# DLRM tower: the eleventh 1000-row table moved from the gather path to the one-hot path, with PSUM bank lists and engine schedules redrawn

A Trainium2 kernel in raw Bass, reviewed for correctness before it was run.

## The reference

~~~python
import numpy as np
import jax
import jax.numpy as jnp
def _softmax(x, axis=-1):
    return jax.nn.softmax(x, axis=axis)
def _gelu(x):
    return jax.nn.gelu(x, approximate=True)
def _silu(x):
    return jax.nn.silu(x)
def _sigmoid(x):
    return jax.nn.sigmoid(x)
def _layernorm(x, axis=-1, eps=1e-05):
    m = jnp.mean(x, axis=axis, keepdims=True)
    v = jnp.var(x, axis=axis, keepdims=True)
    return (x - m) / jnp.sqrt(v + eps)
def _scatter_add(tgt, idx, src, axis=0):
    return tgt.at[idx].add(src)
def _segment_sum(src, seg, n):
    return jax.ops.segment_sum(src, seg, n)
kernel_name = 'mk_dlrm_tower_d1_rec_r8_0f5ca0'
def setup_inputs(seed: int=0):
    np.random.seed(seed)
    _w = jnp.asarray
    def _rec_inputs():
        import jax
        import jax.numpy as jnp
        _tk = jax.random.key(seed)
        ids = jnp.stack([jax.random.randint(jax.random.fold_in(_tk, 200 + f), (512,), 0, v, jnp.int32) for f, v in enumerate([125000, 12500, 1000, 1250, 12500, 1000, 1000, 12500, 1250, 1000, 1250, 1000, 1000, 1000, 1250, 12500, 12500, 1000, 1250, 1250, 12500, 12500, 1000, 1000, 12500, 1000])], axis=1)
        tbl_0 = 0.05 * jax.random.normal(jax.random.fold_in(_tk, 500 + 0), (125000, 128), jnp.float32)
        tbl_1 = 0.05 * jax.random.normal(jax.random.fold_in(_tk, 500 + 1), (12500, 128), jnp.float32)
        tbl_2 = 0.05 * jax.random.normal(jax.random.fold_in(_tk, 500 + 2), (1000, 128), jnp.float32)
        tbl_3 = 0.05 * jax.random.normal(jax.random.fold_in(_tk, 500 + 3), (1250, 128), jnp.float32)
        tbl_4 = 0.05 * jax.random.normal(jax.random.fold_in(_tk, 500 + 4), (12500, 128), jnp.float32)
        tbl_5 = 0.05 * jax.random.normal(jax.random.fold_in(_tk, 500 + 5), (1000, 128), jnp.float32)
        tbl_6 = 0.05 * jax.random.normal(jax.random.fold_in(_tk, 500 + 6), (1000, 128), jnp.float32)
        tbl_7 = 0.05 * jax.random.normal(jax.random.fold_in(_tk, 500 + 7), (12500, 128), jnp.float32)
        tbl_8 = 0.05 * jax.random.normal(jax.random.fold_in(_tk, 500 + 8), (1250, 128), jnp.float32)
        tbl_9 = 0.05 * jax.random.normal(jax.random.fold_in(_tk, 500 + 9), (1000, 128), jnp.float32)
        tbl_10 = 0.05 * jax.random.normal(jax.random.fold_in(_tk, 500 + 10), (1250, 128), jnp.float32)
        tbl_11 = 0.05 * jax.random.normal(jax.random.fold_in(_tk, 500 + 11), (1000, 128), jnp.float32)
        tbl_12 = 0.05 * jax.random.normal(jax.random.fold_in(_tk, 500 + 12), (1000, 128), jnp.float32)
        tbl_13 = 0.05 * jax.random.normal(jax.random.fold_in(_tk, 500 + 13), (1000, 128), jnp.float32)
        tbl_14 = 0.05 * jax.random.normal(jax.random.fold_in(_tk, 500 + 14), (1250, 128), jnp.float32)
        tbl_15 = 0.05 * jax.random.normal(jax.random.fold_in(_tk, 500 + 15), (12500, 128), jnp.float32)
        tbl_16 = 0.05 * jax.random.normal(jax.random.fold_in(_tk, 500 + 16), (12500, 128), jnp.float32)
        tbl_17 = 0.05 * jax.random.normal(jax.random.fold_in(_tk, 500 + 17), (1000, 128), jnp.float32)
        tbl_18 = 0.05 * jax.random.normal(jax.random.fold_in(_tk, 500 + 18), (1250, 128), jnp.float32)
        tbl_19 = 0.05 * jax.random.normal(jax.random.fold_in(_tk, 500 + 19), (1250, 128), jnp.float32)
        tbl_20 = 0.05 * jax.random.normal(jax.random.fold_in(_tk, 500 + 20), (12500, 128), jnp.float32)
        tbl_21 = 0.05 * jax.random.normal(jax.random.fold_in(_tk, 500 + 21), (12500, 128), jnp.float32)
        tbl_22 = 0.05 * jax.random.normal(jax.random.fold_in(_tk, 500 + 22), (1000, 128), jnp.float32)
        tbl_23 = 0.05 * jax.random.normal(jax.random.fold_in(_tk, 500 + 23), (1000, 128), jnp.float32)
        tbl_24 = 0.05 * jax.random.normal(jax.random.fold_in(_tk, 500 + 24), (12500, 128), jnp.float32)
        tbl_25 = 0.05 * jax.random.normal(jax.random.fold_in(_tk, 500 + 25), (1000, 128), jnp.float32)
        _rk = jax.random.fold_in(_tk, 7)
        r_dense_features = -0.000520686 + 1.00062 * jax.random.normal(jax.random.fold_in(_rk, 101), (512, 128), jnp.float32)
        W_top1 = 0.0405887 * jax.random.normal(jax.random.fold_in(_tk, 801), (607, 512), jnp.float32)
        W_top2 = 0.0441942 * jax.random.normal(jax.random.fold_in(_tk, 802), (512, 256), jnp.float32)
        W_top3 = 0.0625 * jax.random.normal(jax.random.fold_in(_tk, 803), (256, 1), jnp.float32)
        b_top1 = jnp.zeros((512,), jnp.float32)
        b_top2 = jnp.zeros((256,), jnp.float32)
        return (r_dense_features, ids, tbl_0, tbl_1, tbl_2, tbl_3, tbl_4, tbl_5, tbl_6, tbl_7, tbl_8, tbl_9, tbl_10, tbl_11, tbl_12, tbl_13, tbl_14, tbl_15, tbl_16, tbl_17, tbl_18, tbl_19, tbl_20, tbl_21, tbl_22, tbl_23, tbl_24, tbl_25, W_top1, b_top1, W_top2, b_top2, W_top3)
    r_dense_features, ids, tbl_0, tbl_1, tbl_2, tbl_3, tbl_4, tbl_5, tbl_6, tbl_7, tbl_8, tbl_9, tbl_10, tbl_11, tbl_12, tbl_13, tbl_14, tbl_15, tbl_16, tbl_17, tbl_18, tbl_19, tbl_20, tbl_21, tbl_22, tbl_23, tbl_24, tbl_25, W_top1, b_top1, W_top2, b_top2, W_top3 = _rec_inputs()
    def _L0_rec_setup():
        import jax, jax.numpy as jnp
        import numpy as np
        B, F, D = (2048, 26, 128)
        key = jax.random.key(seed)
        k1, k2 = jax.random.split(key)
        dense_features = jax.random.normal(k1, (B, D), dtype=jnp.float32)
        sparse_values = jax.random.normal(k2, (B, F, D), dtype=jnp.float32)
        return {'dense_features': dense_features, 'sparse_values': sparse_values}
    _L0_rec_all = _L0_rec_setup()
    _L0_rec_in = {k: v for k, v in _L0_rec_all.items() if k in ()}
    del _L0_rec_all
    return {'r_dense_features': r_dense_features, 'ids': ids, 'tbl_0': tbl_0, 'tbl_1': tbl_1, 'tbl_2': tbl_2, 'tbl_3': tbl_3, 'tbl_4': tbl_4, 'tbl_5': tbl_5, 'tbl_6': tbl_6, 'tbl_7': tbl_7, 'tbl_8': tbl_8, 'tbl_9': tbl_9, 'tbl_10': tbl_10, 'tbl_11': tbl_11, 'tbl_12': tbl_12, 'tbl_13': tbl_13, 'tbl_14': tbl_14, 'tbl_15': tbl_15, 'tbl_16': tbl_16, 'tbl_17': tbl_17, 'tbl_18': tbl_18, 'tbl_19': tbl_19, 'tbl_20': tbl_20, 'tbl_21': tbl_21, 'tbl_22': tbl_22, 'tbl_23': tbl_23, 'tbl_24': tbl_24, 'tbl_25': tbl_25, 'W_top1': W_top1, 'b_top1': b_top1, 'W_top2': W_top2, 'b_top2': b_top2, 'W_top3': W_top3}
def reference(r_dense_features, ids, tbl_0, tbl_1, tbl_2, tbl_3, tbl_4, tbl_5, tbl_6, tbl_7, tbl_8, tbl_9, tbl_10, tbl_11, tbl_12, tbl_13, tbl_14, tbl_15, tbl_16, tbl_17, tbl_18, tbl_19, tbl_20, tbl_21, tbl_22, tbl_23, tbl_24, tbl_25, W_top1, b_top1, W_top2, b_top2, W_top3):
    import jax
    import jax.numpy as jnp
    def _L0_rec_ref(dense_features, sparse_values):
        import jax, jax.numpy as jnp
        import numpy as np
        B, F, D = (2048, 26, 128)
        sd = jnp.einsum('bfd,bd->bf', sparse_values, dense_features)
        ss = jnp.einsum('bfd,bgd->bfg', sparse_values, sparse_values)
        iu, ju = jnp.triu_indices(F, k=1)
        pairs = ss[:, iu, ju]
        return jnp.concatenate([dense_features, sd, pairs], axis=1)
    e = jnp.stack([tbl_0[ids[:, 0]], tbl_1[ids[:, 1]], tbl_2[ids[:, 2]], tbl_3[ids[:, 3]], tbl_4[ids[:, 4]], tbl_5[ids[:, 5]], tbl_6[ids[:, 6]], tbl_7[ids[:, 7]], tbl_8[ids[:, 8]], tbl_9[ids[:, 9]], tbl_10[ids[:, 10]], tbl_11[ids[:, 11]], tbl_12[ids[:, 12]], tbl_13[ids[:, 13]], tbl_14[ids[:, 14]], tbl_15[ids[:, 15]], tbl_16[ids[:, 16]], tbl_17[ids[:, 17]], tbl_18[ids[:, 18]], tbl_19[ids[:, 19]], tbl_20[ids[:, 20]], tbl_21[ids[:, 21]], tbl_22[ids[:, 22]], tbl_23[ids[:, 23]], tbl_24[ids[:, 24]], tbl_25[ids[:, 25]]], axis=1)
    z = _L0_rec_ref(r_dense_features, e)
    z = z.reshape(z.shape[0], -1)
    h = jnp.concatenate([z, r_dense_features], axis=1)
    h = jnp.maximum(h @ W_top1 + b_top1, 0.0)
    h = jnp.maximum(h @ W_top2 + b_top2, 0.0)
    y = h @ W_top3
    return y
_drawn_inputs = setup_inputs
def setup_inputs(seed=0):
    import zlib
    import numpy as np
    out = dict(_drawn_inputs(seed))
    spreads = {'b_top1': (0.0, 0.1), 'b_top2': (0.0, 0.1)}
    factors = {}
    for name, (base, spread) in spreads.items():
        noise = np.random.default_rng([zlib.crc32(name.encode()), seed]).standard_normal(out[name].shape)
        drawn = base * np.exp(spread * noise) if base else spread * noise
        out[name] = jnp.asarray(drawn.astype(out[name].dtype))
    for name, factor in factors.items():
        out[name] = (out[name] * factor).astype(out[name].dtype)
    return out
~~~

## The kernel before

This version passed the check below.

~~~python
from contextlib import ExitStack
import concourse.bass as bass
from concourse import mybir
from concourse.alu_op_type import AluOpType as ALU
P = 128
B = 512
ROWS = [125000, 12500, 1000, 1250, 12500, 1000, 1000, 12500, 1250, 1000, 1250, 1000, 1000, 1000,
        1250, 12500, 12500, 1000, 1250, 1250, 12500, 12500, 1000, 1000, 12500, 1000]
F = len(ROWS)
D = 128
H1, H2 = 512, 256
BT = B // P
SEL_ROWS = 1000
SEL = [f for f in range(F) if ROWS[f] == SEL_ROWS][:10]
GAT = [f for f in range(F) if f not in SEL]
NS, NG = len(SEL), len(GAT)
SK = 8
SP = SEL_ROWS // SK
SPLIT = SP // 16 * 16
AK = 1
VK = SK - AK
OH = 8
PICKS = 5
LK = 2
OA = 2
PB = 3
TB = 3
VP = 32
NV = F + 1
COLS = 28
DENSE_AT, SEL_AT, GAT_AT = 0, 1, 1 + NS
VECTOR_OF = [0] + [1 + f for f in SEL] + [1 + f for f in GAT]
TWICE = VP - NV
QV = 4
GROUPS = [(t, a, min(NG, a + QV)) for t in range(BT) for a in range(0, NG, QV)]
GROUPS_OF = [[n for n, group in enumerate(GROUPS) if group[0] == t] for t in range(BT)]
GP = P // 4
NEAR, RUN, FAR = 19, 13, 8
FAR_FIRST = (NEAR * VP - 2, NEAR * VP + NEAR + 1)
PAIRS = NEAR * RUN + 2 * FAR * FAR
KC = 3
CR = PAIRS // KC
KH = H1 // P
MH = H2 // P
BANK = 512
TR, GRAM = 0, 6
Z_BANK, H1_BANKS, H2_BANK = 2, (4, 5), 3
LAST = BT - 1
WARM, PAD, PAD_LAST = 0, 0, 12
SEL_GROUPS = ((0, 3), (3, 6), (6, 8), (8, 10))
SEL_BANKS = ((5, 6, 7), (2, 3, 4))
GROUP_AT = [j for j, (a, b) in enumerate(SEL_GROUPS) for _ in range(a, b)]
IDS_AT = (2, 3, 4, 0, 1, 2, 3, 4, 2, 3)
IDS_BEHIND = {5: 0, 6: 1, 7: 2, 8: 5, 9: 6}
def dlrm_tower(nc, x, ids, ids_sel, tables, w_pairs, w_dense, w2, small, y):
    fp32 = mybir.dt.float32
    fp32r = mybir.dt.float32r
    u32 = mybir.dt.uint32
    i32 = mybir.dt.int32
    ACT = mybir.ActivationFunctionType
    with ExitStack() as ctx:
        def sb(name, shape, dt=fp32):
            return ctx.enter_context(nc.sbuf_tensor(name, shape, dt))
        def sem(name):
            return ctx.enter_context(nc.semaphore(name))
        ids_sb = sb("ids_sb", [P, BT, F], u32)
        ids_raw = sb("ids_raw", [NS, B], i32)
        ids_f = sb("ids_f", [P, B], fp32r)
        pick = sb("pick", [P, NS, SP], fp32r)
        ids_all = sb("ids_all", [P, NS, B], mybir.dt.float16)
        x_sb = sb("x_sb", [P, B])
        emb = sb("emb", [P, BT, NG, D])
        row_int = sb("row_int", [P, SK], i32)
        row_no = sb("row_no", [P, SK])
        row_neg = sb("row_neg", [P, SK])
        part = sb("part", [P, PB, SK * D])
        table_hi = sb("table_hi", [P, TB, SK, D], fp32r)
        table_lo = sb("table_lo", [P, TB, SK, D], fp32r)
        onehot = sb("onehot", [P, OH, B], fp32r)
        onehot_a = sb("onehot_a", [P, OA, B], fp32r)
        vecs = sb("vecs", [P, B, VP])
        gram = sb("gram", [P, 2, COLS * VP])
        picked = sb("picked", [P, PAIRS])
        pairs = sb("pairs", [P, 2, KC, P])
        wp = sb("wp", [P, KC, H1])
        wd = sb("wd", [P, H1])
        w2_sb = sb("w2_sb", [P, KH, H2])
        small_sb = sb("small_sb", [P, KH + 2 * MH])
        h1 = sb("h1", [P, 2, KH, P])
        h2 = sb("h2", [P, 2, MH, P])
        y_sb = sb("y_sb", [1, B])
        ident = sb("ident", [P, P])
        zeros = sb("zeros", [P, B], mybir.dt.bfloat16)
        ps = ctx.enter_context(nc.psum_tensor("ps", [P, 8 * BANK], fp32))
        def bank(b, n=1):
            return ps[:, b * BANK:(b + n) * BANK]
        def sel_bank(n):
            return SEL_BANKS[GROUP_AT[n] % 2][n - SEL_GROUPS[GROUP_AT[n]][0]]
        wd_two = part[:, NS % PB, :].rearrange("p (a n) -> p a n", a=2)
        b1_sb = small_sb[:, 0:KH]
        b2_sb = small_sb[:, KH:KH + MH]
        w3_sb = small_sb[:, KH + MH:KH + 2 * MH]
        ids_in = sem("ids_in")
        ids_sel_in = sem("ids_sel_in")
        x_in = sem("x_in")
        first_part_in = [sem(f"first_part_in{i}") for i in range(2)]
        part_in = [sem(f"part_in{i}") for i in range(PB)]
        weights_in = sem("weights_in")
        emb_in = [sem(f"emb_in{n}") for n in range(len(GROUPS))]
        ident_step = sem("ident_step")
        first_pick_ready = sem("first_pick_ready")
        pick_ready = sem("pick_ready")
        zeros_ready = sem("zeros_ready")
        ids_f_ready = sem("ids_f_ready")
        row_int_ready = sem("row_int_ready")
        row_no_ready = sem("row_no_ready")
        row_neg_ready = sem("row_neg_ready")
        wd_ready = sem("wd_ready")
        ids_spread = sem("ids_spread")
        ids_kept = sem("ids_kept")
        hi_ready = sem("hi_ready")
        lo_ready = sem("lo_ready")
        onehot_ready = sem("onehot_ready")
        distance_ready = sem("distance_ready")
        onehot_a_ready = sem("onehot_a_ready")
        onehot_used = sem("onehot_used")
        sel_kept = sem("sel_kept")
        dense_kept = sem("dense_kept")
        twice_kept = sem("twice_kept")
        quad_transposed = sem("quad_transposed")
        quad_kept = sem("quad_kept")
        gram_done = sem("gram_done")
        gram_kept = sem("gram_kept")
        picked_ready = sem("picked_ready")
        last_far_ready = sem("last_far_ready")
        pairs_done = sem("pairs_done")
        pairs_kept = sem("pairs_kept")
        h1_done = sem("h1_done")
        h1_kept_act = sem("h1_kept_act")
        h1_kept_dve = sem("h1_kept_dve")
        h2_done = sem("h2_done")
        h2_kept_act = sem("h2_kept_act")
        h2_kept_dve = sem("h2_kept_dve")
        y_done = sem("y_done")
        y_kept = sem("y_kept")
        y_out = sem("y_out")
        def dve_onehot_use(c):
            return c // VK * SK + c % VK + 1
        def act_onehot_use(c):
            return c // AK * SK + VK + c % AK + 1
        def parts_landed(n):
            return 32 * (n // PB + (n % PB > 0))
        def splits(n):
            return n + 2
        def lo_splits(n, k=SK - 1):
            return n * (SK // LK) + k // LK + 1
        def h1_place(t, n):
            if t == LAST and n == KH - 1:
                return bank(TR)[:, 0:P]
            return bank(H1_BANKS[n // 2])[:, n % 2 * P:(n % 2 + 1) * P]
        def h2_place(t, m):
            if m == 0:
                return bank(H2_BANK)[:, 0:P]
            return bank(GRAM + 1)[:, 0:P] if t == LAST else bank(H1_BANKS[1])[:, 2 * P:3 * P]
        def last_pairs_place(k):
            return bank(GRAM if k else Z_BANK)[0:CR, k * P:(k + 1) * P]
        HALF = (slice(0, SK // 2), slice(SK // 2, SK))
        def part_rows(n):
            return part[0:SP, n % PB, :].rearrange("p (k d) -> p k d", k=SK)
        block = ctx.enter_context(nc.Block())
        @block.sync
        def _(sp):
            def load_rows(n, ks, loaded):
                src = tables[SEL[n]].rearrange("(p k) d -> p k d", k=SK)
                dst = part[:, n % PB, :].rearrange("p (k d) -> p k d", k=SK)
                for rows in (slice(0, SPLIT), slice(SPLIT, SP)):
                    sp.dma_start(dst[rows, ks, :], src[rows, ks, :]).then_inc(loaded, 16)
            def load_table(n):
                if n >= PB:
                    sp.wait_ge(hi_ready, splits(n - PB))
                    sp.wait_ge(lo_ready, lo_splits(n - PB))
                load_rows(n, slice(0, SK), part_in[n % PB])
            sp.dma_start(ids_sb[:, :, :], ids).then_inc(ids_in, 16)
            sp.dma_start(ids_raw[:, :], ids_sel).then_inc(ids_sel_in, 16)
            load_rows(0, HALF[0], first_part_in[0])
            load_rows(0, HALF[1], first_part_in[1])
            for n in range(1, 5):
                load_table(n)
            sp.dma_start(x_sb[:, :], x).then_inc(x_in, 16)
            for n in range(5, NS):
                load_table(n)
            sp.dma_start(wp[:, :, :], w_pairs.rearrange("k p n -> p k n")).then_inc(weights_in, 16)
            sp.wait_ge(hi_ready, splits(NS - PB))
            sp.wait_ge(lo_ready, lo_splits(NS - PB))
            sp.dma_start(wd_two, w_dense.rearrange("a p n -> p a n")).then_inc(weights_in, 16)
            sp.dma_start(w2_sb[:, :, :], w2.rearrange("(k p) n -> p k n", p=P)).then_inc(weights_in, 16)
            sp.dma_start(small_sb[:, :], small).then_inc(weights_in, 16)
            for t in range(BT):
                sp.wait_ge(y_kept, t + 1)
                sp.dma_start(y[t * P:(t + 1) * P, :].rearrange("n a -> a n"),
                             y_sb[:, t * P:(t + 1) * P]).then_inc(y_out, 16)
            sp.wait_ge(y_out, 16 * BT)
        @block.gpsimd
        def _(pool):
            pool.iota(row_int[:, :], pattern=[[1, SK]], base=0, channel_multiplier=SK).then_inc(row_int_ready, 1)
            pool.memset(ident[:, :], 0.0).then_inc(ident_step, 1)
            pool.wait_ge(ident_step, 1)
            pool.affine_select(out=ident[:, :], in_=ident[:, :], compare_op=ALU.not_equal, fill=1.0,
                               base=0, pattern=[[-1, P]], channel_multiplier=1).then_inc(ident_step, 1)
            pool.wait_ge(ids_in, 16)
            for n, (t, a, b) in enumerate(GROUPS):
                for i in range(a, b):
                    pool.indirect_dma_start(
                        out=emb[:, t, i, :], out_offset=None, in_=tables[GAT[i]],
                        in_offset=bass.IndirectOffsetOnAxis(ap=ids_sb[:, t, GAT[i]:GAT[i] + 1], axis=0),
                    ).then_inc(emb_in[n], 16)
        @block.tensor
        def _(pe):
            def spread_ids(n):
                if n == 0:
                    pe.wait_ge(ids_f_ready, 1)
                    pe.wait_ge(first_pick_ready, 1)
                if n == PICKS:
                    pe.wait_ge(pick_ready, 1)
                if n in IDS_BEHIND:
                    pe.wait_ge(ids_kept, IDS_BEHIND[n] + 1)
                nc.tensor.matmul(bank(IDS_AT[n])[0:SP, :], pick[0:NS, n, :], ids_f[0:NS, :],
                                 start=True, stop=True).then_inc(ids_spread, 1)
            def select(n):
                j = GROUP_AT[n]
                if n:
                    pe.wait_ge(lo_ready, lo_splits(n))
                if n == SEL_GROUPS[1][0]:
                    pe.wait_ge(ids_kept, NS)
                if j >= 2:
                    pe.wait_ge(sel_kept, j - 1)
                for k in range(SK):
                    if k % LK == 0 and n == 0:
                        pe.wait_ge(lo_ready, lo_splits(n, k))
                    if k < VK:
                        pe.wait_ge(onehot_ready, n * VK + k + 1)
                        hot = onehot[0:SP, (n * VK + k) % OH, :]
                    else:
                        c = n * AK + k - VK
                        pe.wait_ge(onehot_a_ready, c + 1)
                        hot = onehot_a[0:SP, c % OA, :]
                    out = bank(sel_bank(n))
                    nc.tensor.matmul(out, table_hi[0:SP, n % TB, k, :], hot, start=(k == 0), stop=False)
                    nc.tensor.matmul(out, table_lo[0:SP, n % TB, k, :], hot,
                                     start=False, stop=(k == SK - 1)).then_inc(onehot_used, 1)
            def transpose_quad(n):
                t, a, b = GROUPS[n]
                if n == 0:
                    pe.wait_ge(ident_step, 2)
                pe.wait_ge(emb_in[n], 16 * (b - a))
                if n >= 2:
                    pe.wait_ge(quad_kept, n - 1)
                for i in range(b - a):
                    last = nc.tensor.transpose(bank(TR + n % 2)[:, i * P:(i + 1) * P], emb[:, t, a + i, :], ident[:, :])
                last.then_inc(quad_transposed, 1)
            def gram_half(t, half):
                if half == 0:
                    pe.wait_ge(quad_kept, GROUPS_OF[t][-1] + 1)
                    if t == 0:
                        pe.wait_ge(twice_kept, 1)
                        pe.wait_ge(sel_kept, len(SEL_GROUPS))
                    else:
                        pe.wait_ge(gram_kept, 2 * t)
                for g in range(half * GP // 2, (half + 1) * GP // 2):
                    for s in range(4):
                        c = t * P + s * GP + g
                        last = nc.tensor.matmul(
                            ps[s * VP:(s + 1) * VP, GRAM * BANK + g * VP:GRAM * BANK + g * VP + COLS],
                            vecs[:, c, :], vecs[:, c, 0:COLS], start=True, stop=True)
                if half:
                    last.then_inc(gram_done, 1)
            def transpose_pairs(t):
                pe.wait_ge(picked_ready, 3 * (t + 1))
                if t:
                    pe.wait_ge(pairs_kept, t)
                for k in range(KC):
                    last = nc.tensor.transpose(bank(Z_BANK)[0:CR, k * P:(k + 1) * P],
                                               picked[:, k * CR:(k + 1) * CR], ident[:, :])
                last.then_inc(pairs_done, 1)
            def layer1_dense(t):
                if t == 0:
                    pe.wait_ge(sel_kept, len(SEL_GROUPS) - 1)
                    pe.wait_ge(x_in, 16)
                    pe.wait_ge(weights_in, 64)
                    pe.wait_ge(wd_ready, 1)
                else:
                    pe.wait_ge(h1_kept_act, KH // 2 * t)
                    pe.wait_ge(h1_kept_dve, KH // 2 * t)
                    pe.wait_ge(h2_kept_dve, t)
                if t == LAST:
                    pe.wait_ge(quad_kept, len(GROUPS) - 1)
                for n in range(KH):
                    nc.tensor.matmul(h1_place(t, n), wd[:, n * P:(n + 1) * P], x_sb[:, t * P:(t + 1) * P],
                                     start=(n % 2 == 0 or t == LAST and n == KH - 1), stop=False)
            def keep_warm(n, rows=P, cols=B, free=Z_BANK):
                for _ in range(n):
                    nc.tensor.matmul(bank(free)[0:rows, 0:cols], zeros[:, 0:rows], zeros[:, 0:cols],
                                     start=True, stop=True)
            def transpose_last_pairs(part):
                t = LAST
                if part == 0:
                    pe.wait_ge(picked_ready, 3 * t + 1)
                    pe.wait_ge(pairs_kept, t)
                else:
                    pe.wait_ge(last_far_ready, 2)
                for k in range(1) if part == 0 else range(1, KC):
                    last = nc.tensor.transpose(last_pairs_place(k), picked[:, k * CR:(k + 1) * CR], ident[:, :])
                last.then_inc(pairs_done, 1)
            def last_layer1_pairs(part):
                t = LAST
                pe.wait_ge(pairs_kept, t + 1 + part)
                for n in range(KH):
                    for k in range(1) if part == 0 else range(1, KC):
                        last = nc.tensor.matmul(h1_place(t, n), wp[0:CR, k, n * P:(n + 1) * P], pairs[0:CR, t % 2, k, :],
                                                start=False, stop=(k == KC - 1 and n > 0))
                    if part and n:
                        last.then_inc(h1_done, 1)
            def layer1_pairs(t, half):
                pe.wait_ge(pairs_kept, t + 1)
                for n in range(half * KH // 2, (half + 1) * KH // 2):
                    for k in range(KC):
                        last = nc.tensor.matmul(h1_place(t, n), wp[0:CR, k, n * P:(n + 1) * P], pairs[0:CR, t % 2, k, :],
                                                start=False, stop=(k == KC - 1 and n % 2 == 1))
                    if n % 2:
                        last.then_inc(h1_done, 1)
            def layer2(t):
                pe.wait_ge(h1_kept_act, KH // 2 * (t + 1))
                pe.wait_ge(h1_kept_dve, KH // 2 * (t + 1))
                if t:
                    pe.wait_ge(y_kept, t)
                for m in range(MH):
                    for k in range(KH):
                        last = nc.tensor.matmul(h2_place(t, m), w2_sb[:, k, m * P:(m + 1) * P], h1[:, t % 2, k, :],
                                                start=(k == 0), stop=(k == KH - 1))
                    last.then_inc(h2_done, 1)
            def last_layer2():
                t = LAST
                pe.wait_ge(y_kept, t)
                pe.wait_ge(h2_kept_dve, t)
                pe.wait_ge(h1_kept_act, KH // 2 * (t + 1))
                for k in range(KH):
                    if k >= KH // 2:
                        pe.wait_ge(h1_kept_dve, KH // 2 * t + k - KH // 2 + 1)
                    for m in range(MH):
                        last = nc.tensor.matmul(h2_place(t, m), w2_sb[:, k, m * P:(m + 1) * P], h1[:, t % 2, k, :],
                                                start=(k == 0), stop=(k == KH - 1))
                        if k == KH - 1:
                            last.then_inc(h2_done, 1)
            def layer3(t):
                pe.wait_ge(h2_kept_act, t + 1)
                for m in range(MH):
                    if m == 1:
                        pe.wait_ge(h2_kept_dve, t + 1)
                    last = nc.tensor.matmul(bank(H2_BANK)[0:1, 2 * P:3 * P], w3_sb[:, m:m + 1], h2[:, t % 2, m, :],
                                            start=(m == 0), stop=(m == MH - 1))
                last.then_inc(y_done, 1)
            pe.wait_ge(zeros_ready, 1)
            keep_warm(6, free=GRAM + 1)
            for n in range(5):
                spread_ids(n)
            keep_warm(PAD, VP, VP, free=GRAM + 1)
            keep_warm(WARM, free=GRAM + 1)
            select(0)
            for n in range(5, 8):
                spread_ids(n)
            select(1)
            for n in range(8, NS):
                spread_ids(n)
            transpose_quad(0)
            select(2)
            select(3)
            transpose_quad(1)
            select(4)
            transpose_quad(2)
            select(5)
            transpose_quad(3)
            select(6)
            select(7)
            transpose_quad(4)
            select(8)
            transpose_quad(5)
            select(9)
            layer1_dense(0)
            keep_warm(4, free=GRAM + 1)
            gram_half(0, 0)
            gram_half(0, 1)
            transpose_quad(6)
            transpose_quad(7)
            keep_warm(2)
            gram_half(1, 0)
            keep_warm(3)
            transpose_pairs(0)
            keep_warm(2, free=H2_BANK)
            layer1_pairs(0, 0)
            layer1_pairs(0, 1)
            gram_half(1, 1)
            transpose_quad(8)
            layer2(0)
            transpose_pairs(1)
            layer3(0)
            layer1_dense(1)
            layer1_pairs(1, 0)
            layer1_pairs(1, 1)
            transpose_quad(9)
            layer2(1)
            transpose_quad(10)
            layer3(1)
            layer1_dense(2)
            transpose_quad(11)
            keep_warm(2)
            gram_half(2, 0)
            transpose_quad(12)
            keep_warm(3)
            gram_half(2, 1)
            keep_warm(5)
            transpose_pairs(2)
            transpose_quad(13)
            layer1_pairs(2, 0)
            layer1_pairs(2, 1)
            layer2(2)
            layer3(2)
            transpose_quad(14)
            layer1_dense(3)
            keep_warm(PAD_LAST, VP, VP)
            keep_warm(12)
            transpose_quad(15)
            keep_warm(2)
            gram_half(3, 0)
            gram_half(3, 1)
            keep_warm(5)
            transpose_last_pairs(0)
            transpose_last_pairs(1)
            last_layer1_pairs(0)
            last_layer1_pairs(1)
            last_layer2()
            layer3(3)
        @block.scalar
        def _(act):
            def keep_ids(n):
                act.wait_ge(ids_spread, n + 1)
                act.activation(ids_all[0:SP, n, :], bank(IDS_AT[n])[0:SP, :], ACT.Copy).then_inc(ids_kept, 1)
            def split_hi(n):
                if n >= TB:
                    act.wait_ge(onehot_used, SK * (n - TB + 1))
                act.wait_ge(part_in[n % PB], parts_landed(n))
                act.activation(table_hi[0:SP, n % TB, :, :], part_rows(n), ACT.Copy).then_inc(hi_ready, 1)
            def split_first_hi(half):
                act.wait_ge(first_part_in[half], 32)
                act.activation(table_hi[0:SP, 0, HALF[half], :], part_rows(0)[:, HALF[half], :],
                               ACT.Copy).then_inc(hi_ready, 1)
            def one_hots(n):
                if n == 0:
                    act.wait_ge(row_neg_ready, 1)
                act.wait_ge(ids_kept, n + 1)
                for k in range(VK, SK):
                    c = n * AK + k - VK
                    if c >= OA:
                        act.wait_ge(onehot_used, act_onehot_use(c - OA))
                    hot = onehot_a[0:SP, c % OA, :]
                    act.activation(hot, ids_all[0:SP, n, :], ACT.Abs,
                                   bias=row_neg[0:SP, k:k + 1]).then_inc(distance_ready, 1)
                    act.wait_ge(distance_ready, c + 1)
                    act.activation(hot, hot.bitcast(fp32), ACT.Relu,
                                   bias=1.0, scale=-1.0).then_inc(onehot_a_ready, 1)
            def keep_selected(j):
                a, b = SEL_GROUPS[j]
                act.wait_ge(onehot_used, SK * b)
                src = ps[:, :].rearrange("p (v c) -> p c v", v=8)
                first, step = sel_bank(a), sel_bank(a + 1) - sel_bank(a)
                assert [sel_bank(n) for n in range(a, b)] == [first + step * i for i in range(b - a)]
                act.activation(vecs[:, :, SEL_AT + a:SEL_AT + b], src[:, :, first:first + step * (b - a):step],
                               ACT.Copy).then_inc(sel_kept, 1)
            def keep_quad(n):
                t, a, b = GROUPS[n]
                act.wait_ge(quad_transposed, n + 1)
                dst = vecs[:, t * P:(t + 1) * P, GAT_AT + a:GAT_AT + b]
                src = bank(TR + n % 2)[:, 0:(b - a) * P].rearrange("p (v c) -> p c v", v=b - a)
                act.activation(dst, src, ACT.Copy).then_inc(quad_kept, 1)
            def pick_near(t):
                act.wait_ge(gram_kept, 2 * t + 1)
                if t:
                    act.wait_ge(pairs_done, t)
                src = gram[:, t % 2, 1:1 + NEAR * (VP + 1)].rearrange("p (w a) -> p w a", w=NEAR)[:, :, 0:RUN]
                act.activation(picked[:, 0:NEAR * RUN].rearrange("p (w a) -> p w a", w=NEAR), src,
                               ACT.Copy).then_inc(picked_ready, 1)
            def pick_far(t):
                act.wait_ge(gram_kept, 2 * t + 2)
                dst = picked[:, NEAR * RUN:PAIRS].rearrange("p (b w a) -> p b w a", b=2, w=FAR)
                for b, first in enumerate(FAR_FIRST):
                    src = gram[:, t % 2, first:first + FAR * (VP + 1)].rearrange("p (w a) -> p w a", w=FAR)[:, :, 0:FAR]
                    act.activation(dst[:, b, :, :], src, ACT.Copy).then_inc(picked_ready, 1)
            def keep_pairs(t):
                act.wait_ge(pairs_done, t + 1)
                act.activation(pairs[0:CR, t % 2, :, :].rearrange("p k c -> p (k c)"), bank(Z_BANK)[0:CR, 0:KC * P],
                               ACT.Copy).then_inc(pairs_kept, 1)
            def keep_last_pairs(part):
                act.wait_ge(pairs_done, LAST + 1 + part)
                ks = slice(1, KC) if part else slice(0, 1)
                src = bank(GRAM if part else Z_BANK)[0:CR, ks.start * P:ks.stop * P]
                act.activation(pairs[0:CR, LAST % 2, ks, :].rearrange("p k c -> p (k c)"), src,
                               ACT.Copy).then_inc(pairs_kept, 1)
            def keep_h1(t):
                act.wait_ge(h1_done, 2 * t + 1)
                for n in range(KH // 2):
                    act.activation(h1[:, t % 2, n, :], h1_place(t, n), ACT.Relu,
                                   bias=b1_sb[:, n:n + 1]).then_inc(h1_kept_act, 1)
            def keep_h2(t):
                act.wait_ge(h2_done, 2 * t + 1)
                act.activation(h2[:, t % 2, 0, :], h2_place(t, 0), ACT.Relu, bias=b2_sb[:, 0:1]).then_inc(h2_kept_act, 1)
            def keep_y(t):
                act.wait_ge(y_done, t + 1)
                act.activation(y_sb[:, t * P:(t + 1) * P], bank(H2_BANK)[0:1, 2 * P:3 * P],
                               ACT.Copy).then_inc(y_kept, 1)
            keep_ids(0)
            split_first_hi(0)
            split_first_hi(1)
            keep_ids(1)
            split_hi(1)
            one_hots(0)
            keep_ids(2)
            split_hi(2)
            keep_ids(3)
            one_hots(1)
            keep_ids(4)
            keep_ids(5)
            split_hi(3)
            keep_ids(6)
            one_hots(2)
            keep_ids(7)
            keep_quad(0)
            split_hi(4)
            keep_ids(8)
            keep_ids(9)
            one_hots(3)
            keep_selected(0)
            split_hi(5)
            one_hots(4)
            keep_quad(1)
            split_hi(6)
            one_hots(5)
            keep_quad(2)
            split_hi(7)
            one_hots(6)
            keep_selected(1)
            keep_quad(3)
            split_hi(8)
            one_hots(7)
            split_hi(9)
            one_hots(8)
            keep_selected(2)
            keep_quad(4)
            one_hots(9)
            keep_quad(5)
            keep_selected(3)
            keep_quad(6)
            keep_quad(7)
            pick_near(0)
            pick_far(0)
            keep_pairs(0)
            act.wait_ge(weights_in, 64)
            keep_h1(0)
            keep_quad(8)
            pick_near(1)
            pick_far(1)
            keep_h2(0)
            keep_pairs(1)
            keep_y(0)
            keep_h1(1)
            keep_quad(9)
            keep_h2(1)
            keep_quad(10)
            keep_y(1)
            keep_quad(11)
            keep_quad(12)
            pick_near(2)
            pick_far(2)
            keep_pairs(2)
            keep_quad(13)
            keep_h1(2)
            keep_h2(2)
            keep_y(2)
            keep_quad(14)
            keep_quad(15)
            pick_near(3)
            keep_last_pairs(0)
            keep_last_pairs(1)
            keep_h1(3)
            keep_h2(3)
            keep_y(3)
        @block.vector
        def _(dve):
            def split_lo(n, k):
                if n == 0:
                    dve.wait_ge(hi_ready, k // (SK // 2) + 1)
                elif k == 0:
                    dve.wait_ge(hi_ready, splits(n))
                if n >= TB and k == 0:
                    dve.wait_ge(onehot_used, SK * (n - TB + 1))
                ks = slice(k, k + LK)
                dve.tensor_tensor(table_lo[0:SP, n % TB, ks, :], part_rows(n)[:, ks, :],
                                  table_hi[0:SP, n % TB, ks, :].bitcast(fp32), ALU.subtract).then_inc(lo_ready, 1)
            def one_hot(n, k):
                if k == 0:
                    dve.wait_ge(ids_kept, n + 1)
                c = n * VK + k
                if c >= OH:
                    dve.wait_ge(onehot_used, dve_onehot_use(c - OH))
                dve.tensor_scalar(onehot[0:SP, c % OH, :], ids_all[0:SP, n, :], row_no[0:SP, k:k + 1], None,
                                  ALU.is_equal).then_inc(onehot_ready, 1)
            def keep_dense():
                dve.wait_ge(x_in, 16)
                dve.tensor_copy(vecs[:, :, DENSE_AT], x_sb[:, :]).then_inc(dense_kept, 1)
                dve.wait_ge(dense_kept, 1)
                dve.wait_ge(sel_kept, GROUP_AT[TWICE - 2] + 1)
                dve.tensor_copy(vecs[:, :, NV:VP], vecs[:, :, 0:TWICE]).then_inc(twice_kept, 1)
            def keep_gram(t):
                dve.wait_ge(gram_done, t + 1)
                if t >= 2:
                    dve.wait_ge(picked_ready, 3 * (t - 1))
                for w in (slice(0, NEAR), slice(NEAR, COLS)):
                    dve.transpose(gram[:, t % 2, w.start * VP:w.stop * VP].rearrange("p (w i) -> p w i", i=VP),
                                  bank(GRAM, 2).rearrange("p (g w) -> p w g", w=VP)[:, w, :]).then_inc(gram_kept, 1)
            def keep_h1(t):
                for n in range(KH // 2, KH):
                    dve.wait_ge(h1_done, 2 * t + 2 + (t == LAST and n == KH - 1))
                    dve.tensor_scalar(h1[:, t % 2, n, :], h1_place(t, n),
                                      b1_sb[:, n:n + 1], 0.0, ALU.add, ALU.max).then_inc(h1_kept_dve, 1)
            def keep_h2(t):
                dve.wait_ge(h2_done, 2 * t + 2)
                dve.tensor_scalar(h2[:, t % 2, 1, :], h2_place(t, 1), b2_sb[:, 1:2], 0.0,
                                  ALU.add, ALU.max).then_inc(h2_kept_dve, 1)
            def pick_last_far():
                dve.wait_ge(gram_kept, 2 * BT)
                dst = picked[:, NEAR * RUN:PAIRS].rearrange("p (b w a) -> p b w a", b=2, w=FAR)
                for b, first in enumerate(FAR_FIRST):
                    src = gram[:, LAST % 2, first:first + FAR * (VP + 1)].rearrange("p (w a) -> p w a", w=FAR)[:, :, 0:FAR]
                    dve.tensor_copy(dst[:, b, :, :], src).then_inc(last_far_ready, 1)
            def fill_pick(a, b, ready):
                dve.tensor_copy(pick[0:NS, a:b, :], ident[0:NS, a:b].rearrange("p (n a) -> p n a", a=1).broadcast_to(
                    [NS, b - a, SP])).then_inc(ready, 1)
            dve.memset(zeros[:, :], 0.0).then_inc(zeros_ready, 1)
            dve.wait_ge(row_int_ready, 1)
            dve.tensor_copy(row_no[:, :], row_int[:, :]).then_inc(row_no_ready, 1)
            dve.tensor_scalar(row_neg[:, :], row_int[:, :], -1.0, None, ALU.mult).then_inc(row_neg_ready, 1)
            dve.wait_ge(ident_step, 2)
            fill_pick(0, PICKS, first_pick_ready)
            dve.wait_ge(ids_sel_in, 16)
            dve.tensor_copy(ids_f[0:NS, :], ids_raw[:, :]).then_inc(ids_f_ready, 1)
            fill_pick(PICKS, NS, pick_ready)
            dve.wait_ge(row_no_ready, 1)
            one_hot(0, 0)
            one_hot(0, 1)
            split_lo(0, 0)
            split_lo(0, 2)
            one_hot(0, 2)
            split_lo(0, 4)
            split_lo(0, 6)
            one_hot(0, 3)
            one_hot(0, 4)
            split_lo(1, 0)
            split_lo(1, 2)
            one_hot(0, 5)
            one_hot(0, 6)
            split_lo(1, 4)
            split_lo(1, 6)
            for n in range(1, NS):
                for k in range(VK):
                    one_hot(n, k)
                    if k % LK == LK - 1 or k == VK - 1:
                        if n < NS - 1:
                            split_lo(n + 1, k // LK * LK)
            dve.wait_ge(weights_in, 64)
            dve.tensor_tensor(wd[:, :], wd_two[:, 0, :], wd_two[:, 1, :], ALU.add).then_inc(wd_ready, 1)
            keep_dense()
            keep_gram(0)
            keep_h1(0)
            keep_gram(1)
            keep_h2(0)
            keep_h1(1)
            keep_h2(1)
            keep_gram(2)
            keep_h1(2)
            keep_h2(2)
            keep_gram(3)
            pick_last_far()
            keep_h1(3)
            keep_h2(3)
def pair_rows():
    import numpy as np
    zero = 607
    vector_at = [VECTOR_OF[p % NV] for p in range(VP)]
    rows = np.full((KC, P), zero)
    taken = set()
    near = [1 + w * (VP + 1) + a for w in range(NEAR) for a in range(RUN)]
    far = [first + w * (VP + 1) + a for first in FAR_FIRST for w in range(FAR) for a in range(FAR)]
    for n, z in enumerate(near + far):
        w, i = divmod(z, VP)
        a, b = sorted((vector_at[w], vector_at[i]))
        if a == b or (a, b) in taken:
            continue
        taken.add((a, b))
        rows[n // CR, n % CR] = D + b - 1 if a == 0 else D + F + (a - 1) * F - a * (a - 1) // 2 + (b - a - 1)
    assert len(taken) == NV * (NV - 1) // 2
    return rows
def kernel(**inputs):
    import numpy as np
    import concourse.bacc as bacc
    from concourse.bass_utils import run_bass_kernel_spmd
    nc = bacc.Bacc("TRN2", target_bir_lowering=False, num_devices=1)
    w1 = np.asarray(inputs["W_top1"])
    padded = np.concatenate([w1, np.zeros((1, H1), w1.dtype)])
    small = np.concatenate([np.asarray(inputs["b_top1"]).reshape(KH, P), np.asarray(inputs["b_top2"]).reshape(MH, P),
                            np.asarray(inputs["W_top3"]).reshape(MH, P)]).T
    data = {"x": np.asarray(inputs["r_dense_features"]).T, "ids": np.asarray(inputs["ids"]).reshape(BT, P, F).transpose(1, 0, 2),
            "ids_sel": np.asarray(inputs["ids"])[:, SEL].T}
    data.update({f"tbl_{f}": inputs[f"tbl_{f}"] for f in range(F)})
    data.update(w_pairs=padded[pair_rows()], w_dense=np.stack([w1[:D], w1[-D:]]),
                w2=inputs["W_top2"], small=small)
    arrays, aps = {}, {}
    for name, value in data.items():
        a = np.ascontiguousarray(value)
        arrays[f"in_{name}"] = a.view(np.uint32) if name == "ids" else a
        a = arrays[f"in_{name}"]
        aps[name] = nc.dram_tensor(f"in_{name}", a.shape, mybir.dt.from_np(a.dtype), kind="ExternalInput").ap()
    y = nc.dram_tensor("out_y", (B, 1), mybir.dt.float32, kind="ExternalOutput").ap()
    dlrm_tower(nc, aps["x"], aps["ids"], aps["ids_sel"], [aps[f"tbl_{f}"] for f in range(F)], aps["w_pairs"],
               aps["w_dense"], aps["w2"], aps["small"], y)
    r = run_bass_kernel_spmd(nc, [arrays], core_ids=[0])
    return r.results[0]["out_y"]
~~~

## The change

The kernel looks up 1000-row tables by one-hot matmuls and the other tables by indirect DMA. The change sends all eleven 1000-row tables through the matmul path, leaving fifteen gathered tables, and extends the selection groups, the id-spreading banks and their reuse waits to match. The TensorE and ScalarE schedules are reordered so that transposes, gram halves and the selections of the last tables fill gaps that warm-up matmuls used to fill.

~~~diff
--- before.py
+++ after.py
@@ -10,9 +10,9 @@
 D = 128
 H1, H2 = 512, 256
 BT = B // P
 SEL_ROWS = 1000
-SEL = [f for f in range(F) if ROWS[f] == SEL_ROWS][:10]
+SEL = [f for f in range(F) if ROWS[f] == SEL_ROWS]
 GAT = [f for f in range(F) if f not in SEL]
 NS, NG = len(SEL), len(GAT)
 SK = 8
 SP = SEL_ROWS // SK
@@ -45,14 +45,14 @@
 BANK = 512
 TR, GRAM = 0, 6
 Z_BANK, H1_BANKS, H2_BANK = 2, (4, 5), 3
 LAST = BT - 1
-WARM, PAD, PAD_LAST = 0, 0, 12
-SEL_GROUPS = ((0, 3), (3, 6), (6, 8), (8, 10))
+WARM, PAD, PAD_LAST = 0, 0, 7
+SEL_GROUPS = ((0, 3), (3, 6), (6, 9), (9, 11))
 SEL_BANKS = ((5, 6, 7), (2, 3, 4))
 GROUP_AT = [j for j, (a, b) in enumerate(SEL_GROUPS) for _ in range(a, b)]
-IDS_AT = (2, 3, 4, 0, 1, 2, 3, 4, 2, 3)
-IDS_BEHIND = {5: 0, 6: 1, 7: 2, 8: 5, 9: 6}
+IDS_AT = (2, 3, 4, 0, 1, 2, 3, 4, 2, 3, 4)
+IDS_BEHIND = {5: 0, 6: 1, 7: 2, 8: 5, 9: 6, 10: 7}
 def dlrm_tower(nc, x, ids, ids_sel, tables, w_pairs, w_dense, w2, small, y):
     fp32 = mybir.dt.float32
     fp32r = mybir.dt.float32r
     u32 = mybir.dt.uint32
@@ -382,53 +382,49 @@
             select(6)
             select(7)
             transpose_quad(4)
             select(8)
+            select(9)
+            select(10)
             transpose_quad(5)
-            select(9)
+            transpose_quad(6)
+            keep_warm(2, free=GRAM + 1)
+            gram_half(0, 0)
+            transpose_quad(7)
             layer1_dense(0)
-            keep_warm(4, free=GRAM + 1)
-            gram_half(0, 0)
             gram_half(0, 1)
-            transpose_quad(6)
-            transpose_quad(7)
+            transpose_quad(8)
             keep_warm(2)
             gram_half(1, 0)
-            keep_warm(3)
             transpose_pairs(0)
-            keep_warm(2, free=H2_BANK)
+            transpose_quad(9)
             layer1_pairs(0, 0)
             layer1_pairs(0, 1)
             gram_half(1, 1)
-            transpose_quad(8)
             layer2(0)
+            transpose_quad(10)
             transpose_pairs(1)
             layer3(0)
             layer1_dense(1)
             layer1_pairs(1, 0)
+            transpose_quad(11)
             layer1_pairs(1, 1)
-            transpose_quad(9)
+            gram_half(2, 0)
             layer2(1)
-            transpose_quad(10)
+            gram_half(2, 1)
+            transpose_quad(12)
             layer3(1)
             layer1_dense(2)
-            transpose_quad(11)
-            keep_warm(2)
-            gram_half(2, 0)
-            transpose_quad(12)
-            keep_warm(3)
-            gram_half(2, 1)
-            keep_warm(5)
             transpose_pairs(2)
             transpose_quad(13)
             layer1_pairs(2, 0)
             layer1_pairs(2, 1)
+            transpose_quad(14)
             layer2(2)
             layer3(2)
-            transpose_quad(14)
             layer1_dense(3)
             keep_warm(PAD_LAST, VP, VP)
-            keep_warm(12)
+            keep_warm(4)
             transpose_quad(15)
             keep_warm(2)
             gram_half(3, 0)
             gram_half(3, 1)
@@ -549,43 +545,45 @@
             keep_selected(1)
             keep_quad(3)
             split_hi(8)
             one_hots(7)
+            keep_quad(4)
             split_hi(9)
             one_hots(8)
+            split_hi(10)
+            one_hots(9)
             keep_selected(2)
-            keep_quad(4)
-            one_hots(9)
+            one_hots(10)
+            keep_selected(3)
             keep_quad(5)
-            keep_selected(3)
             keep_quad(6)
             keep_quad(7)
+            keep_quad(8)
             pick_near(0)
             pick_far(0)
             keep_pairs(0)
+            keep_quad(9)
             act.wait_ge(weights_in, 64)
             keep_h1(0)
-            keep_quad(8)
             pick_near(1)
             pick_far(1)
             keep_h2(0)
+            keep_quad(10)
             keep_pairs(1)
             keep_y(0)
+            keep_quad(11)
             keep_h1(1)
-            keep_quad(9)
             keep_h2(1)
-            keep_quad(10)
-            keep_y(1)
-            keep_quad(11)
             keep_quad(12)
             pick_near(2)
             pick_far(2)
+            keep_y(1)
             keep_pairs(2)
             keep_quad(13)
             keep_h1(2)
+            keep_quad(14)
             keep_h2(2)
             keep_y(2)
-            keep_quad(14)
             keep_quad(15)
             pick_near(3)
             keep_last_pairs(0)
             keep_last_pairs(1)
~~~

## The check

The check is the build for the chip, then a run in the instruction-level simulator with its race detector on. The run must end, and the outputs must be finite and agree with the reference within bounds. The ways it can end:

A. it passes
B. a data race: two accesses to the same memory (SBUF, PSUM or DRAM) that nothing orders, a PSUM bank conflict among them
C. a semaphore race: a wait that different increments can meet, or an increment or clear that is not ordered with a wait and can change what the wait sees
D. deadlock or hang: instructions wait on each other for ever, whether the build finds the cycle, the simulator stops, or the run times out
E. NaN or inf turns up in an output or on the way
F. wrong values: finite, but they differ from the reference by more than the check allows
G. a read of memory that was never written or still holds another tile's data, or an access out of bounds
H. the build refuses the kernel: no space, an operand or instruction that the hardware rules do not allow, or a check of the builder such as low-precision accumulation
I. the chip stops the program with an error

## The review, before the run

**Sizes.** `SEL` without `[:10]` holds tables 2, 5, 6, 9, 11, 12, 13, 17, 22, 23 and 25. So NS = 11, NG = 15 and `GAT_AT` = 12. There are still 16 groups, the last of each batch tile with three members. `emb_in` waits use `16 * (b - a)` and `keep_quad` uses `v=b - a`, so the short group is handled. `pick` and `ids_all` grow by about 1.5 KB per partition and `emb` shrinks by 2 KB, so SBUF use falls slightly.

**Table loads.** `parts_landed(10)` = 128, and tables 1, 4, 7 and 10 each add 32 to `part_in[1]`. `wd_two` moves to slot 11 % 3 = 2, last used by table 8. The sync engine waits for `splits(8)` = 10 and `lo_splits(8)` = 36, which cover table 8. Safe.

**Selection banks.** Group 2 now uses banks 5, 6, 7 and group 3 uses banks 2, 3. The assert in `keep_selected` holds for both. `keep_warm(2, free=GRAM + 1)` writes bank 7, which `keep_selected(2)` reads, with no direct wait on `sel_kept` >= 3. It is ordered indirectly: `select(10)` waits for `onehot_a_ready` >= 11, which ScalarE raises in `one_hots(10)`, after `keep_selected(2)` in its own order. This is thin but holds.

**Later schedule.** `gram_half(0, 0)` waits for `sel_kept` 4, so `layer1_dense(0)` finds banks 4 and 5 free. Gram halves of tile t wait for `gram_kept` >= 2t. The removed `keep_warm` calls write only scratch zeros.

**Spreading and keeping ids.** This part deserves the least trust.
- TensorE spreads in loops. The last, `for n in range(8, NS): spread_ids(n)`, now also runs n = 10, into bank 4, behind `ids_kept` >= 8. That wait covers `keep_ids(7)`, the previous reader of bank 4.
- DVE builds one-hots in `for n in range(1, NS)`, so it also follows NS.
- ScalarE has no loop. It calls `keep_ids(0)` to `keep_ids(9)` one by one, the last two just before `one_hots(3)`. The edited ScalarE part starts later, at `keep_selected(1)`. It adds `split_hi(10)` and `one_hots(10)`, but no `keep_ids(10)`. The line offset between the last two hunks stays at -4, so nothing was inserted between them.

Only `keep_ids` increments `ids_kept`, once per call, so it ends at 10.

**Waits on that count.** Three places need 11:
- `select(3)`: `if n == SEL_GROUPS[1][0]: pe.wait_ge(ids_kept, NS)`, with `SEL_GROUPS[1][0]` = 3 and NS = 11.
- `one_hots(10)` on ScalarE: `act.wait_ge(ids_kept, n + 1)`.
- `one_hot(10, 0)` on DVE: the same count.

TensorE reaches its wait first. Selections 0, 1 and 2 finish and `onehot_used` stands at 24. `lo_ready` for table 3 can reach 16, then the wait for `ids_kept` >= 11 blocks.

ScalarE passes `keep_selected(0)` (needs 24), `split_hi(5)` (24) and `one_hots(4)` (`act_onehot_use(2)` = 24). It stops in `keep_quad(1)`, because `transpose_quad(1)` follows `select(3)` on TensorE.

DVE fills its eight one-hot slots and stops at c = 29, where `dve_onehot_use(21)` = 25. The sync engine then waits for splits that never come. No remaining instruction can raise `ids_kept`, so the stall does not depend on timing.

**What could come first.** Everything up to `select(2)` keeps its old order, apart from `spread_ids(10)`, which is guarded. The unwritten `ids_all[:, 10, :]` would be a bad read, but `one_hot(10, ...)` and `one_hots(10)` sit behind the same unmet count. Operand dtypes match the passing version, so a refusal by the builder on those grounds is unlikely.

Chances: A 2%, B 2%, C 1%, D 92%, E 0.5%, F 0.5%, G 1%, H 1%, I 0%.

Forecast: D

## The result

The version deadlocked.

~~~text
DeadlockException: Deadlock detected!
simulate(): machine quiescent with 7 timeline(s) still parked — deadlock:
  core 0 I-1481: parked on SemWait { wait: SyncWait { sync_type: semaphore, id: 145, ant_name: Some("quad_transposed"), wait_mode: sem_ge_imm, wait_value: Some(2), wait_reg: None }, receive_overhead_ns: 8 }
  core 0 I-1483: parked on DeviceAcquire { device: Engine { engine: Activation, component: WAIT_STAGE }, role: OTHER, parts: DeviceParts { mask: 65535, mode: 0 } }
  core 0 I-1718: parked on SemWait { wait: SyncWait { sync_type: semaphore, id: 141, ant_name: Some("onehot_used"), wait_mode: sem_ge_imm, wait_value: Some(25), wait_reg: None }, receive_overhead_ns: 7 }
  core 0 I-1720: parked on DeviceAcquire { device: Engine { engine: DVE, component: WAIT_STAGE }, role: OTHER, parts: DeviceParts { mask: 65535, mode: 0 } }
  core 0 I-1917: parked on SemWait { wait: SyncWait { sync_type: semaphore, id: 96, ant_name: Some("barrier_Pool_Activation_PE_DVE_SP_gather"), wait_mode: sem_ge_imm, wait_value: Some(4), wait_reg: None }, receive_overhead_ns: 8 }
  core 0 I-414: parked on SemWait { wait: SyncWait { sync_type: semaphore, id: 135, ant_name: Some("ids_kept"), wait_mode: sem_ge_imm, wait_value: Some(11), wait_reg: None }, receive_overhead_ns: 12 }
  core 0 I-85: parked on SemWait { wait: SyncWait { sync_type: semaphore, id: 137, ant_name: Some("lo_ready"), wait_mode: sem_ge_imm, wait_value: Some(24), wait_reg: None }, receive_overhead_ns: 0 }
  Core 0: PE is stuck at I-414 (EventSemaphore, just before kernel.py:248): ids_kept (Sem135) is 10 and must be >= 11. Everything found on this core that adds to it has run; ACT I-1464 (Activation, kernel.py:442) is the last in program order.
  Core 0: PL is stuck at I-1917 (EventSemaphore, just after kernel.py:213): barrier_Pool_Activation_PE_DVE_SP_gather (Sem96) is 0 and must be >= 4. ACT I-1908 (Drain, just after kernel.py:513) would add 1, but comes 82 instructions after I-1481, where ACT is stuck; 3 more instructions would add to it.
  Core 0: ACT is stuck at I-1481 (Activation, kernel.py:479): quad_transposed (Sem145) is 1 and must be >= 2. PE I-442 (Matmult, kernel.py:259) would add 1, but comes 20 instructions after I-414, where PE is stuck; 14 more instructions would add to it.
  Core 0: DVE is stuck at I-1718 (TensorScalarPtr, kernel.py:611): onehot_used (Sem141) is 24 and must be >= 25. PE I-416 (Matmult, kernel.py:249) would add 1, but comes 2 instructions after I-414, where PE is stuck; 63 more instructions would add to it.
[cut]
~~~

## The repair

A later version passed the same check. Against the failing version:

~~~diff
--- before.py
+++ after.py
@@ -46,7 +46,7 @@
 TR, GRAM = 0, 6
 Z_BANK, H1_BANKS, H2_BANK = 2, (4, 5), 3
 LAST = BT - 1
-WARM, PAD, PAD_LAST = 0, 0, 7
+WARM, PAD, PAD_LAST = 0, 0, 16
 SEL_GROUPS = ((0, 3), (3, 6), (6, 9), (9, 11))
 SEL_BANKS = ((5, 6, 7), (2, 3, 4))
 GROUP_AT = [j for j, (a, b) in enumerate(SEL_GROUPS) for _ in range(a, b)]
@@ -391,9 +391,9 @@
             gram_half(0, 0)
             transpose_quad(7)
             layer1_dense(0)
+            transpose_quad(8)
             gram_half(0, 1)
-            transpose_quad(8)
-            keep_warm(2)
+            keep_warm(4)
             gram_half(1, 0)
             transpose_pairs(0)
             transpose_quad(9)
@@ -532,6 +532,7 @@
             split_hi(4)
             keep_ids(8)
             keep_ids(9)
+            keep_ids(10)
             one_hots(3)
             keep_selected(0)
             split_hi(5)
@@ -546,9 +547,9 @@
             keep_quad(3)
             split_hi(8)
             one_hots(7)
-            keep_quad(4)
             split_hi(9)
             one_hots(8)
+            keep_quad(4)
             split_hi(10)
             one_hots(9)
             keep_selected(2)
~~~

## Which parts matter

Each of these was run through the same check:

- only the part of the repair at lines 49 to 49 (from `WARM, PAD, PAD_LAST = 0, 0, 7`) of the failing version: deadlocked, as before
- only the part of the repair at lines 394 to 396 (from `gram_half(0, 1)`) of the failing version: deadlocked, as before
- only the part of the repair at lines 535 to 535 (from `one_hots(3)`) of the failing version: passed the check
- only the part of the repair at lines 549 to 552 (from `keep_quad(4)`) of the failing version: deadlocked, as before

## Why

**The fault.** With eleven tables, `ids_kept` must reach 11, but ScalarE raises it only ten times. The increment comes only from `act.activation(ids_all[0:SP, n, :], bank(IDS_AT[n])[0:SP, :], ACT.Copy).then_inc(ids_kept, 1)` inside `keep_ids`. The change takes `[:10]` off `SEL`, which makes NS = 11. The loops bounded by NS follow on their own: TensorE's `for n in range(8, NS):` now also runs `spread_ids(10)`. ScalarE lists its calls one by one, and the list still ends at `keep_ids(9)`.

**Order of events.** TensorE runs, in code order, `spread_ids(10)`, `transpose_quad(0)`, `select(2)`, `select(3)`, `transpose_quad(1)`. In `select(3)` the test `if n == SEL_GROUPS[1][0]:` is true, and `pe.wait_ge(ids_kept, NS)` asks for 11. The tool reports `ids_kept (Sem135) is 10 and must be >= 11` and adds `Everything found on this core that adds to it has run`. So the root is not a cycle: no increment is left anywhere.

The other engines stop behind that wait:
- **ScalarE**, after `keep_ids(9)`, runs `one_hots(3)`, `keep_selected(0)`, `split_hi(5)`, `one_hots(4)`, then `keep_quad(1)`. That last call needs `quad_transposed` >= 2, and the second increment is in `transpose_quad(1)`, after TensorE's stuck wait.
- **DVE** needs `onehot_used` >= 25. Selections 0 to 2 give 3 × 8 = 24. The wait belongs to c = 29, that is table 4, k = 1: `dve_onehot_use(21)` = 21 // 7 * 8 + 0 + 1 = 25.
- **SP** needs `lo_ready` >= 24, which is `lo_splits(5)`, in `load_table(8)`. DVE has split tables 0 to 4, four steps each, so the count is 20.
- **Pool** has issued all its gathers and stands at the closing barrier.

**The repair.** The added `keep_ids(10)` after `keep_ids(9)` removes the fault. Applied alone, it passed the check. It is a cure: it supplies the missing increment and also writes `ids_all[:, 10, :]`, which both one-hot builders read for table 10. Its place suits the order: `spread_ids(10)` comes before `select(3)` on TensorE, and the new call comes before `keep_quad(1)` on ScalarE.

Lowering the wait in `select` to 10 would not have been enough. `one_hots(10)` and `one_hot(10, 0)` also wait for `ids_kept` >= 11. Dropping those waits too would leave them reading an `ids_all` slot that nothing wrote (not run).

**Lines that have nothing to do with it.** Each of the other three parts, applied alone, deadlocked as before: `PAD_LAST` from 7 to 16, the new order of `transpose_quad(8)` and `gram_half(0, 1)` with `keep_warm` there from 2 to 4, and the move of `keep_quad(4)`. The pass of the single line shows that the check needs none of them.

**Not settled.** No run shows whether those three parts change the speed, or whether `keep_ids(10)` could stand elsewhere in ScalarE's list.

## On a chip

A chip would hang too: the code holds ten increments of `ids_kept` and a wait for eleven, so no timing can satisfy it. The Trainium skill's page "Debugging Trainium Hangs" names an unsatisfiable semaphore wait as a cause of kernel hangs, ended by the execution timeout. A run on a chip is not shown.

## The review in hindsight

The review was right, and the tool confirms its account engine by engine: TensorE at `ids_kept` >= 11, ScalarE in `keep_quad(1)`, DVE at 25 uses of `onehot_used`, SP short of splits.

The deciding step was to ask, for each engine, whether its calls come from a loop over NS or from a written list. TensorE and DVE have loops; "ScalarE has no loop." It then used the hunk headers to rule out an inserted call: the offset stays at -4 between the last two hunks, so the unprinted stretch with `keep_ids(8)` and `keep_ids(9)` has the same number of lines as before, and the diff prints no changed line in it. Counting gave 10 against three waits for 11.

The place it called thin, `keep_warm(2, free=GRAM + 1)` against `keep_selected(2)` on bank 7, is borne out by the run of the single-line repair. That run kept those lines and passed with the race detector on.

## What to carry to other kernels

When a size constant grows, go through every engine and separate the loops that use the constant from the call lists written out by hand; the lists do not follow. For each semaphore whose wait names the constant, count the increments in the whole program and compare the total with the largest wait. A complete diff prints every changed line, so an unprinted stretch where a needed line should stand was not edited; the hunk offsets check that no lines were gained or lost there on balance.
